# A change to a kernel

A Trainium2 kernel in raw Bass. Each change is traced through the code before it is run; then its result is given, and at the end why.

## The inputs

From the reference program:

~~~python
kernel_name = 'mk_macaron_d1_jaxref_r4_7f045b'
~~~

The reference program's inputs, by name, type and shape:

~~~text
L0_attn_hidden: float32 [8, 1024, 256]
L0_attn_Wk: float32 [64, 256]
L0_attn_Wv: float32 [64, 256]
L0_attn_Wq: float32 [64, 256]
L0_attn_Wo: float32 [256, 64]
L0_attn_ckw: float32 [64, 4]
L0_attn_ckb: float32 [64]
L0_attn_cvw: float32 [64, 4]
L0_attn_cvb: float32 [64]
L0_attn_cqw: float32 [64, 4]
L0_attn_cqb: float32 [64]
L0_attn_mW1: float32 [64, 64]
L0_attn_mW2: float32 [64, 64]
L0_attn_aW: float32 [64, 256]
L0_attn_ab: float32 [64]
L0_attn_eW: float32 [64, 256]
L0_attn_eb: float32 [64]
L0_attn_tW: float32 [64, 256]
L0_attn_tb: float32 [64]
L0_attn_norm_g: float32 [256]
L0_attn_gW: float32 [256, 256]
L0_attn_gb: float32 [256]
L0_ffn_gate_w: float32 [256, 8]
L0_ffn_w1: float32 [8, 256, 1024]
L0_ffn_w2: float32 [8, 1024, 256]
~~~

## The kernel

This version passes the check below. Parts that the changes do not touch are left out, as marked.

~~~python
from contextlib import ExitStack
import concourse.bass as bass
from concourse import mybir
F32 = mybir.dt.float32
F32R = mybir.dt.float32r
BF16 = mybir.dt.bfloat16
I32 = mybir.dt.int32
ALU = mybir.AluOpType
ACT = mybir.ActivationFunctionType
AX = mybir.AxisListType
P = 128
B, S, H = 8, 1024, 256
D = 64
CH = 128
# ... lines 15 to 17 left out
KH = H // P
E, F, CAP = 8, 1024, 320
SLOTS = E * CAP
ST = SLOTS // P
PAIRS = E // 2
PT = ST // PAIRS
# ... lines 24 to 28 left out
TAPS = 4
BW = B * CH
# ... lines 31 to 39 left out
class Router:
    def __init__(self, nc, sems, ctx, ps, t, name, tiles, blocks):
        def sb(n, shape, dt=F32):
            return ctx.enter_context(nc.sbuf_tensor(f"{name}_{n}", shape, dt))
# ... lines 44 to 117 left out
    def hots(self, dve, q):
        v, t, n = self.nc.vector, self.t, self.tiles
        hot, rows, pairs, shape = self.col_hot, self.row_hot, n // 2, [P, n // 2, ST, 2]
# ... lines 121 to 189 left out
class Weights:
    UNITS = ("up", 0), ("up", 1), ("down", 0), ("down", 1)
    def __init__(self, nc, ctx, sems, t, name, rows_dram, passes_before):
        def sb(n, unit, dt):
            shape = [P, KH, F] if unit[0] == "up" else [P, KF, H]
            return ctx.enter_context(nc.sbuf_tensor(f"{name}_{n}_{unit[0]}{unit[1]}", shape, dt))
        self.nc, self.t, self.rows_dram, self.passes_before = nc, t, rows_dram, passes_before
        self.rows = t["rows"]
# ... lines 198 to 231 left out
def experts(nc, sems, ctx, ps, t, name, weights, result_dram, x_copy=None, copied=None, later=None, spent=None):
    def sem(n):
        return sems[n]
    def sb(n, shape, dt=F32):
        return ctx.enter_context(nc.sbuf_tensor(f"{name}_{n}", shape, dt))
    UP, DOWN = Weights.UNITS[0:2], Weights.UNITS[2:4]
    rows, gathered, before = weights.rows, weights.gathered, weights.passes_before * PAIRS
    stats = sb("stats", [P, PT, 6])
    moments = sb("moments", [P, PT, 2])
    rstd = sb("rstd", [P, PT])
# ... lines 242 to 257 left out
    rstd_done = sem("rstd_done")
# ... lines 259 to 280 left out
    with nc.Block() as block:
# ... lines 282 to 308 left out
                nc.gpsimd.tensor_tensor(rstd[:, n], var_eps[:, n], t["minus_half"][:, n], ALU.pow).then_inc(rstd_done, 1)
# ... lines 310 to 457 left out
        def _(act):
# ... lines 459 to 468 left out
            def turned_tiles(g, i, first):
# ... lines 470 to 473 left out
                src = ps[:, i % 2, 0:KH * (n.stop - n.start)].rearrange("p (k c) -> p k c", k=KH)
# ... lines 475 to 514 left out
        def _(pe):
            mm = nc.tensor.matmul
            def passes(dst, high_l, low_l, high_r, low_r, start, stop):
                mm(dst, high_l, high_r, start=start, stop=False)
                mm(dst, high_l, low_r, start=False, stop=False)
                return mm(dst, low_l, high_r, start=False, stop=stop)
# ... lines 521 to 589 left out
def first_route(nc, sems, moe, ctx, ps, t, xT_dram, weights, x_copy, x_copied):
    def sem(n):
        return sems[n]
    def sb(n, shape, dt=F32):
        return ctx.enter_context(nc.sbuf_tensor(f"first_{n}", shape, dt))
# ... lines 595 to 608 left out
    with nc.Block() as block:
# ... lines 610 to 659 left out
        def _(pe):
            mm = nc.tensor.matmul
# ... lines 662 to 693 left out
class AttentionInputs:
    def __init__(self, nc, ctx, sems, t, d):
        def sb(n, shape):
            return ctx.enter_context(nc.sbuf_tensor(f"att_{n}", shape, F32))
# ... lines 698 to 703 left out
        self.w_high, self.w_low = (ctx.enter_context(nc.sbuf_tensor(f"att_w_{n}", [P, KH, 3 * P + H + D], F32R))
# ... lines 705 to 711 left out
        self.x_norm, self.x_res = (t["rows"][:, i * B:(i + 1) * B, :] for i in range(2))
        self.nc, self.x1 = nc, d["x1"]
        self.folded, self.rounded = sems["folded"], sems["rounded"]
# ... lines 715 to 741 left out
def memory_attention(nc, sems, moe, ctx, ps, t, x_dram, out_dram, given):
    def sem(n):
        return sems[n]
    def sb(n, shape, dt=F32):
        return ctx.enter_context(nc.sbuf_tensor(f"att_{n}", shape, dt))
    def two(n, shape):
        return [sb(f"{n}{i}", shape) for i in range(2)]
    HALF = B // 2
    HW = HALF * CH
    w_high, w_low, w_o, mean, x_norm, x_res = (
        given.w_high, given.w_low, given.w_o, given.mean, given.x_norm, given.x_res)
    KV_COLS, QQ_COLS, AE_COLS, GT_COLS = slice(0, P), slice(P, 2 * P), slice(2 * P, 3 * P), slice(3 * P, 3 * P + H + D)
    conv_kv, conv_q, b_ae, b_gt = given.conv_kv, given.conv_q, given.b_ae, given.b_gt
    fold, fold_low = given.one_fold, given.fold_low
    stats, moments, var_eps, rstd = sb("stats", [P, B, 6]), sb("moments", [P, B, 2]), sb("var_eps", [P, B]), sb("rstd", [P, B])
    minus_mean, shift = sb("minus_mean", [P, B]), sb("shift", [P, B])
    xT_high, xT_low = sb("xT_high", [P, KH, BW], F32R), sb("xT_low", [P, KH, BW], F32R)
    raw_kv, raw_q = sb("raw_kv", [P, B, TAPS - 1 + CH]), sb("raw_q", [P, B, TAPS - 1 + CH])
    keep, eta = sb("keep", [P, B, CH]), sb("eta", [P, B, CH])
    mom = sb("mom", [P, B, CH])
    sig_ae = mom[:].rearrange("p b n -> p (b n)")
    carry = sb("carry", [P, B, CH])
    theta_log = sb("theta_log", [P, B, D])
    theta_sum = sb("theta_sum", [P, B])
    lead, idents = sb("lead", [P, B, CH]), sb("idents", [P, B, CH])
    Q, QAB = given.lent[0:2]
    KV = given.lent[2:4]
    P1, M, AB = sb("P1", [P, B, CH]), sb("M", [P, B, CH]), sb("AB", [P, B, CH])
    spare = sb("spare", [P, 1])
    KM, MIX = sb("KM", [P, B, 2, D]), sb("MIX", [P, B, P])
    GATES, ENDS = two("GATES", [P, B, H + D]), two("ENDS", [P, B, 2])
    THETA, KNORM = two("THETA", [P, B]), two("KNORM", [P, B])
    state, read_w = [given.state, sb("state1", [P, B, 3 * D])], given.read_w
    sig_h, hid, slope = sb("sig_h", [P, B, D]), sb("hid", [P, B, D]), sb("slope", [P, B, D])
    hid_m = sb("hid_m", [P, B, 2, D])
    squares = sb("squares", [P, 3, B, D])
    dpre, grad_w1, grad_w2 = sb("dpre", [P, B, D]), sb("grad_w1", [P, B, D]), sb("grad_w2", [P, B, D])
    k_sq = dpre
    nsum = sb("nsum", [P, 3, B])
    n1, n2, n3, n4, n5, factor = (sb(f"n{i}", [P, B]) for i in range(6))
    hid2, hid2_ab = (sb(n, [P, B, CH]) for n in ("hid2", "hid2_ab"))
    sig_h2 = P2 = hid2
    retrieved = sb("retrieved", [P, HALF, CH])
    o_sq = squares[:].rearrange("p a b n -> p (a b n)")[:, 0:HALF * H].rearrange("p (b n) -> p b n", n=H)
# ... lines 786 to 791 stand in the diff
    var_done, n_clipped, powered = sem("var_done"), sem("n_clipped"), sem("powered")
    x_turned, x_turned_copied, x_turned_split = sem("x_turned"), sem("x_turned_copied"), sem("x_turned_split")
    kv_made, kv_copied, q_made, q_copied = sem("kv_made"), sem("kv_copied"), sem("q_made"), sem("q_copied")
    shift_ready = sem("shift_ready")
    kv_conv, q_conv, halo_kv, halo_q = sem("kv_conv"), sem("q_conv"), sem("halo_kv"), sem("halo_q")
    ae_made, ae_sig, rates_made, keep_ready, eta_ready = (sem(n) for n in ("ae_made", "ae_sig", "rates_made", "keep_ready", "eta_ready"))
    mom_ready, carry_ready, m_ready, ab_ready, ends_ready = (sem(n) for n in ("mom_ready", "carry_ready", "m_ready", "ab_ready", "ends_ready"))
    qab_ready, mix_ready = sem("qab_ready"), sem("mix_ready")
    gate_made, gate_read = sem("gate_made"), sem("gate_read")
    t_abs, t_exp, t_ln, t_soft, t_sum, theta_ready = (sem(n) for n in ("t_abs", "t_exp", "t_ln", "t_soft", "t_sum", "theta_ready"))
    k_turned, k_squared, km_ready, knorm_ready = (sem(n) for n in ("k_turned", "k_squared", "km_ready", "knorm_ready"))
# ... lines 803 to 809 left out
    state_made, state_copied, state_turned, w2_copied, gram_made, gram_copied = (
        sem(n) for n in ("state_made", "state_copied", "state_turned", "w2_copied", "gram_made", "gram_copied"))
    o_made, o_squared, o_meaned, o_rs_ready, gated_ready = (sem(n) for n in ("o_made", "o_squared", "o_meaned", "o_rs_ready", "gated_ready"))
    res_loaded, x2_ready, x2_stored, x2_turned, x2_turned_copied = (
# ... lines 814 to 819 stand in the diff
        return a[bass.ds(c, 1), :, :, :].rearrange("o t b h -> t (o b) h")
    loads = given.loads
# ... lines 822 to 827 stand in the diff
    with nc.Block() as block:
        @block.sync
# ... lines 830 to 849 left out
        def _(pool):
            g = nc.gpsimd
            def prep(c, very_first):
                pool.wait_ge(ab_ready, c + 1)
                pool.wait_ge(q_conv, TAPS * c + TAPS)
# ... lines 855 to 857 left out
                g.tensor_tensor(MIX[:, :, 0:D], bc(fold[:].unsqueeze(1), [P, B, D]),
                                bc(AB[:, :, CH - 1:CH], [P, B, D]), ALU.mult).then_inc(mix_ready, 1)
                g.tensor_tensor(MIX[:, :, D:P], bc(fold_low[:].unsqueeze(1), [P, B, D]),
                                bc(carry[:, :, CH - 1:CH], [P, B, D]), ALU.mult).then_inc(mix_ready, 1)
            def hidden(c, par, first):
                pool.wait_ge(ends_ready, c + 1)
                pool.wait_ge(hid_ready, c + 1)
                if not first:
                    pool.wait_ge(state_made, c)
                g.tensor_tensor(hid_m[:], bc(hid[:].unsqueeze(2), [P, B, 2, D]),
                                bc(ENDS[par][:].unsqueeze(3), [P, B, 2, D]), ALU.mult).then_inc(hid_m_ready, 1)
            def setup():
                g.memset(carry[0:D, :, :], 0.0).then_inc(folded, 1)
                g.memset(state[0][D:P, :, :], 0.0).then_inc(folded, 1)
                pool.wait_ge(folded, 7)
            def first_norm(h):
                n = slice(h * HALF, (h + 1) * HALF)
                pool.wait_ge(var_done, h + 1)
                g.tensor_tensor(rstd[:, n], var_eps[:, n], t["minus_half"][:, n], ALU.pow).then_inc(rstd_done, 1)
                pool.wait_ge(rstd_done, h + 1)
                g.tensor_tensor(shift[:, n], minus_mean[:, n], rstd[:, n], ALU.mult).then_inc(shift_ready, 1)
            def norm(c):
                pool.wait_ge(var_done, c + 2)
                g.tensor_tensor(rstd[:], var_eps[:], t["minus_half"][:, 0:B], ALU.pow).then_inc(rstd_done, 1)
                pool.wait_ge(rstd_done, c + 2)
                g.tensor_tensor(shift[:], minus_mean[:], rstd[:], ALU.mult).then_inc(shift_ready, 1)
            def gradient_norm(c):
                pool.wait_ge(n_clipped, c + 1)
                g.tensor_tensor(n5[:], n4[:], t["minus_half"][:, 0:B], ALU.pow).then_inc(powered, 1)
            def output_power(c, h):
                n = slice(h * HALF, (h + 1) * HALF)
                pool.wait_ge(o_meaned, 2 * c + h + 1)
                g.tensor_tensor(o_rs[:, n], o_mean[:, n], t["minus_half"][:, n], ALU.pow).then_inc(o_rs_ready, 1)
            def residual(c, par, h):
                n = slice(h * HALF, (h + 1) * HALF)
                if h == 0:
                    pool.wait_ge(res_loaded, 16 * c + 16)
                pool.wait_ge(gated_ready, 2 * c + h + 1)
                g.tensor_tensor(x_res[:, n, :], x_res[:, n, :], GATES[par][:, n, 0:H], ALU.add).then_inc(x2_ready, 1)
# ... lines 897 to 924 left out
        def _(dve):
            v = nc.vector
            def start():
                v.memset(lead[:], 0.0).then_inc(folded, 1)
                v.memset(eta[:, :, 0:1], 0.0)
                v.memset(keep[:, :, 0:1], 0.0).then_inc(folded, 1)
                v.memset(spare[:], 0.0).then_inc(lg_read, 1)
                v.memset(raw_kv[:, :, 0:TAPS - 1], 0.0).then_inc(halo_kv, 1)
                v.memset(raw_q[:, :, 0:TAPS - 1], 0.0).then_inc(halo_q, 1)
            def moments_of(c, batches):
                for b in batches:
                    v.bn_stats(stats[:, b, :], x_norm[:, b, :]).then_inc(stats_done, 1)
                dve.wait_ge(stats_done, B * c + batches.stop)
                v.memset(spare[:], 0.0)
                for b in batches:
                    v.bn_aggr(moments[:, b, :], stats[:, b, :]).then_inc(moments_done, 1)
                dve.wait_ge(moments_done, B * c + batches.stop)
                n = slice(batches.start, batches.stop)
                v.tensor_scalar(minus_mean[:, n], moments[:, n, 0], -1.0, None, ALU.mult)
# ... lines 944 to 956 stand in the diff
                    n = slice(h * HW, (h + 1) * HW)
                    v.tensor_tensor(xT_low[:, :, n], src, xT_high[:, :, n].bitcast(F32),
                                    ALU.subtract).then_inc(x_turned_split, 1)
            def tap(c, lane, n):
                y, x, w, done = lane
                j = TAPS - 1 - n
                dve.wait_ge(done, TAPS * c + n)
                v.scalar_tensor_tensor(y[:], x[:, :, j:j + CH], w[:, j:j + 1], y[:], ALU.mult,
                                       ALU.add).then_inc(done, 1)
            def convolve_keys(c, par):
                for n in range(1, TAPS):
                    tap(c, (KV[par], raw_kv, conv_kv, kv_conv), n)
                dve.wait_ge(kv_conv, TAPS * c + TAPS)
                v.tensor_copy(raw_kv[:, :, 0:TAPS - 1], raw_kv[:, :, CH:CH + TAPS - 1]).then_inc(halo_kv, 1)
# ... lines 971 to 988 left out
            def momentum_scans(c):
                dve.wait_ge(eta_ready, c + 1)
                dve.wait_ge(folded, 7)
                v.tensor_tensor_scan(run(mom[:]), run(eta[:]), run(idents[:]), 0.0, ALU.mult,
                                     ALU.add).then_inc(mom_ready, 1)
            def carry_scans(c, first):
                if not first:
                    dve.wait_ge(mix_ready, 2 * c)
                v.tensor_tensor_scan(run(carry[D:P, :, :]), run(eta[D:P, :, :]), run(lead[D:P, :, :]), 0.0, ALU.mult,
                                     ALU.add).then_inc(carry_ready, 1)
            def memory_scans(c, very_first):
                dve.wait_ge(keep_ready, c + 1)
                dve.wait_ge(mom_ready, c + 1)
                if not very_first:
                    dve.wait_ge(p2_ready, c)
                    dve.wait_ge(p1_ready, c)
                    dve.wait_ge(hid2_ab_ready, c)
                    dve.wait_ge(mix_ready, 2 * c)
                v.tensor_tensor_scan(run(M[:]), run(keep[:]), run(mom[:]), 0.0, ALU.mult, ALU.add).then_inc(m_ready, 1)
            def decay_scans(c):
                dve.wait_ge(carry_ready, c + 1)
                v.tensor_tensor_scan(run(AB[:]), run(keep[:]), run(carry[:]), 0.0, ALU.mult,
                                     ALU.add).then_inc(ab_ready, 1)
            def ends(c, par, first):
                dve.wait_ge(m_ready, c + 1)
                if not first:
# ... lines 1015 to 1026 stand in the diff
                dve.wait_ge(t_ln, c + 1)
                v.scalar_tensor_tensor(theta_log[:], GATES[par][:, :, H:], 0.0, theta_log[:], ALU.max,
                                       ALU.add).then_inc(t_soft, 1)
                dve.wait_ge(t_soft, c + 1)
                v.tensor_reduce(theta_sum[:], theta_log[:], AX.X, ALU.add).then_inc(t_sum, 1)
                dve.wait_ge(t_sum, c + 1)
                v.tensor_scalar(THETA[par][:], theta_sum[:], -0.1 * 0.2 / D, None, ALU.mult).then_inc(theta_ready, 1)
            def keys(c, par, first):
                dve.wait_ge(k_turned, c + 1)
                dve.wait_ge(ends_ready, c + 1)
                if not first:
                    dve.wait_ge(state_made, c)
                v.tensor_tensor(KM[:], bc(wide(BB)[:, :, 0:D].unsqueeze(2), [P, B, 2, D]),
                                bc(ENDS[par][:].unsqueeze(3), [P, B, 2, D]), ALU.mult).then_inc(km_ready, 1)
            def key_norms(c, par):
                dve.wait_ge(k_squared, c + 1)
                v.tensor_reduce(KNORM[par][:], k_sq[:], AX.X, ALU.add).then_inc(knorm_ready, 1)
            def scores(c):
                dve.wait_ge(qk_made, c + 1)
                v.tensor_tensor(P1[:], wide(A), M[:], ALU.mult).then_inc(p1_ready, 1)
            def hidden(c, first):
                dve.wait_ge(sig_ready, c + 1)
                if not first:
                    dve.wait_ge(hid_m_ready, c)
                v.tensor_tensor(hid[:], wide(C)[:, :, 0:D], sig_h[:], ALU.mult).then_inc(hid_ready, 1)
            def slope_of(c):
                dve.wait_ge(hid_ready, c + 1)
                v.scalar_tensor_tensor(slope[:], sig_h[:], 1.0, hid[:], ALU.subtract, ALU.mult).then_inc(tmp_ready, 1)
                dve.wait_ge(tmp_ready, c + 1)
                v.tensor_tensor(slope[:], sig_h[:], slope[:], ALU.subtract).then_inc(slope_ready, 1)
            def residual(c):
                dve.wait_ge(res_made, c + 1)
                dve.wait_ge(slope_ready, c + 1)
                v.tensor_tensor(dpre[:], wide(C)[:, :, D:P], slope[:], ALU.mult).then_inc(dpre_ready, 1)
            def gradient_norms(c, par):
                dve.wait_ge(squared, 3 * c + 3)
                v.tensor_reduce(nsum[:], squares[:], AX.X, ALU.add).then_inc(nsum_ready, 1)
                dve.wait_ge(nsum_ready, c + 1)
                dve.wait_ge(knorm_ready, c + 1)
# ... lines 1066 to 1071 left out
            def gradients(c, par):
                dve.wait_ge(powered, c + 1)
                dve.wait_ge(theta_ready, c + 1)
                v.scalar_tensor_tensor(factor[:], n5[:], 1.0, THETA[par][:], ALU.min, ALU.mult).then_inc(small, 1)
                dve.wait_ge(small, 4 * c + 4)
                v.tensor_tensor(grad_w1[:], dpre[:], bc(factor[:].unsqueeze(2), [P, B, D]),
                                ALU.mult).then_inc(grad_w1_ready, 1)
                v.tensor_tensor(grad_w2[:], wide(C)[:, :, 0:D], bc(factor[:].unsqueeze(2), [P, B, D]),
                                ALU.mult).then_inc(grad_w2_ready, 1)
# ... lines 1081 to 1086 left out
            def second_scores(c, par):
                dve.wait_ge(hh_made, c + 1)
                dve.wait_ge(hid2_ab_ready, c + 1)
                v.tensor_tensor(P2[:], wide(DD), M[:], ALU.mult).then_inc(p2_ready, 1)
            def output_mean(c, h):
                n = slice(h * HALF, (h + 1) * HALF)
                dve.wait_ge(o_squared, B * c + HALF * (h + 1))
                v.tensor_scalar(o_mean[:, n], o_sum[:, n], 1.0 / H, EPS, ALU.mult, ALU.add).then_inc(o_meaned, 1)
            def gated_output(c, par, h, src=DD):
                dve.wait_ge(o_rs_ready, 2 * c + h + 1)
                src = src.rearrange("p a (b n) -> p (a b) n", n=H)
                for b in range(HALF):
                    bb = h * HALF + b
                    last = v.scalar_tensor_tensor(GATES[par][:, bb, 0:H], src[:, b, :], o_rs[:, bb:bb + 1],
                                                  GATES[par][:, bb, 0:H], ALU.mult, ALU.mult)
                last.then_inc(gated_ready, 1)
            def logits(c):
                dve.wait_ge(lg_turned, c + 1)
                v.tensor_copy(t["logits"][:].rearrange("p (b c) e -> p b c e", c=NCH)[:, :, bass.ds(c, 1), :],
                              C[:, 1, 2 * P:4 * P].rearrange("p (b o w) -> p b o w", o=1, w=GATE_COLS)[:, :, :, 0:E]
                              ).then_inc(lg_read, 1)
# ... lines 1108 to 1118 stand in the diff
                gradients(c, par)
                if norm_too:
                    stats_of(c + 2)
# ... lines 1122 to 1142 left out
                if not last:
                    scores(c + 1)
                    key_norms(c + 1, 1 - par)
                    hidden(c + 1, False)
                gated_output(c, par, 0)
                if last:
                    output_mean(c, 1)
                    gated_output(c, par, 1, A)
                    dve.wait_ge(gated_ready, 2 * c + 2)
                    v.tensor_tensor(x_res[:, HALF:B, :], x_res[:, HALF:B, :], GATES[par][:, HALF:B, 0:H],
                                    ALU.add).then_inc(x2_late, 1)
# ... lines 1154 to 1173 stand in the diff
                step(i * 2 + 2, 0, False, False)
            step(NCH - 3, 1, False, False)
            step(NCH - 2, 0, False, False, norm_too=False)
# ... lines 1177 to 1179 left out
        def _(act):
            s = nc.scalar
            def turned(c, first, load=True):
                if not first:
                    act.wait_ge(gate_made, 4 * c)
                for h, src in enumerate((A, BB)):
                    act.wait_ge(x_turned, 2 * c + h + 1)
                    if h and load:
                        act.dma_start(x_norm[:], step_of(x_v, c + 1)).then_inc(x_loaded, 16)
                    s.copy(xT_high[:, :, h * HW:(h + 1) * HW], src).then_inc(x_turned_copied, 1)
            def logits(c):
                act.wait_ge(lg_made, c + 1)
                s.copy(along[:].rearrange("p h c -> p (h c)"), C[:, 1, 0:2 * CH]).then_inc(lg_along, 1)
            def normalise_batches(batches):
                for b in batches:
                    s.activation(x_norm[:, b, :], x_norm[:, b, :], ACT.Identity, bias=shift[:, b:b + 1],
                                 scale=rstd[:, b:b + 1]).then_inc(x_normed, 1)
            def normalise(c):
# ... lines 1198 to 1206 stand in the diff
                s.copy(raw_kv[:, :, TAPS - 1:], wide(A)).then_inc(kv_copied, 1)
            def last_tap(c, par, first):
                if not first:
                    act.wait_ge(hh_made, c - 1)
                act.wait_ge(kv_copied, c + 1)
                s.activation(KV[par][:], raw_kv[:, :, TAPS - 1:], ACT.Identity, bias=conv_kv[:, TAPS:TAPS + 1],
                             scale=conv_kv[:, TAPS - 1:TAPS]).then_inc(kv_conv, 1)
# ... lines 1214 to 1220 stand in the diff
                act.wait_ge(q_copied, c + 1)
                s.activation(Q[:], raw_q[:, :, TAPS - 1:], ACT.Identity, bias=conv_q[:, TAPS:TAPS + 1],
                             scale=conv_q[:, TAPS - 1:TAPS]).then_inc(q_conv, 1)
            def sigmoids(c, first):
                act.wait_ge(ae_made, c + 1)
                if not first:
                    act.wait_ge(ends_ready, c)
# ... lines 1228 to 1238 stand in the diff
            def thetas(c, par, first):
                act.wait_ge(gate_read, 4 * c + 4)
                if not first:
                    act.wait_ge(t_sum, c)
                s.activation(theta_log[:], GATES[par][:, :, H:], ACT.Abs).then_inc(t_abs, 1)
                act.wait_ge(t_abs, c + 1)
                s.activation(theta_log[:], theta_log[:], ACT.Exp, scale=-1.0).then_inc(t_exp, 1)
                act.wait_ge(t_exp, c + 1)
                s.activation(theta_log[:], theta_log[:], ACT.Ln, bias=1.0).then_inc(t_ln, 1)
            def keys(c, first, final=False):
                if final:
                    act.wait_ge(k_turned, c + 1)
                else:
                    act.wait_ge(km_ready, c + 1)
                if not first:
                    act.wait_ge(grad_w1_ready, c)
                s.activation(k_sq[:], wide(BB)[:, :, 0:D], ACT.Square).then_inc(k_squared, 1)
            def hidden(c, first):
                act.wait_ge(pre_made, c + 1)
                if not first:
                    act.wait_ge(slope_ready, c)
                s.activation(sig_h[:], wide(C)[:, :, 0:D], ACT.Sigmoid).then_inc(sig_ready, 1)
            def hidden_turned(c, par, first):
                act.wait_ge(hid_turned, c + 1)
                s.copy(KV[par][0:D, :, :], wide(C)[0:D, :, :]).then_inc(hid_turned_copied, 1)
                if not first:
                    output_norms(c - 1, first, 1)
                    act.wait_ge(o_squared, B * c)
                s.activation(squares[:, 0, :, :], hid[:], ACT.Square).then_inc(squared, 1)
            def gradients(c):
                act.wait_ge(dpre_ready, c + 1)
                s.activation(squares[:, 1, :, :], wide(C)[:, :, 0:D], ACT.Square).then_inc(squared, 1)
                s.activation(squares[:, 2, :, :], dpre[:], ACT.Square).then_inc(squared, 1)
            def second_hidden(c):
                act.wait_ge(pre2_made, c + 1)
                s.activation(sig_h2[:], wide(DD), ACT.Sigmoid).then_inc(sig2_ready, 1)
            def retrieve(c):
                act.wait_ge(ret_made, c + 1)
                s.copy(retrieved[:], paired).then_inc(ret_copied, 1)
# ... lines 1278 to 1283 left out
            def new_turned(n):
                act.wait_ge(state_turned, n + 1)
                s.mul(read_w[D:P, :, D:P], wide(C)[D:P, :, 0:D], -1.0).then_inc(w2_copied, 1)
            def new_gram(n):
                act.wait_ge(gram_made, n + 1)
                s.copy(read_w[0:D, :, D:P],
                       C[0:D, 0, :].rearrange("p (b n) -> p b n", n=D)).then_inc(gram_copied, 1)
            def output_norms(c, first, h, src=DD):
                act.wait_ge(o_made, 2 * c + h + 1)
                if h or not first:
                    act.wait_ge(o_squared, B * c + HALF * h)
                if h == 0 and not first:
                    act.wait_ge(o_meaned, 2 * c)
                o = src.rearrange("p a (b n) -> p (a b) n", n=H)
                for b in range(HALF):
                    bb = h * HALF + b
                    s.activation(o_sq[:, b, :], o[:, b, :], ACT.Square,
                                 accum_out=o_sum[:, bb:bb + 1]).then_inc(o_squared, 1)
            def result_turned(c, h, src=DD):
                act.wait_ge(x2_turned, 2 * c + h + 1)
                s.copy(x2T[:, :, h * HW:(h + 1) * HW], src).then_inc(x2_turned_copied, 1)
# ... lines 1305 to 1312 stand in the diff
                    result_turned(c - 1, 0)
                if not last:
                    last_tap(c + 1, 1 - par, first)
                    q_projection(c + 1, False)
# ... lines 1317 to 1334 left out
                if not last:
                    thetas(c + 1, 1 - par, False)
                    keys(c + 1, False, final)
# ... lines 1338 to 1357 stand in the diff
                step(i * 2 + 2, 0, False, False)
            step(NCH - 3, 1, False, False)
            step(NCH - 2, 0, False, False, load=False, final=True)
            step(NCH - 1, 1, False, True, load=False)
            result_turned(NCH - 1, 0, BB)
            result_turned(NCH - 1, 1, DD)
            logits(NCH - 1)
        @block.tensor
        def _(pe):
# ... lines 1367 to 1374 stand in the diff
                            last = nc.tensor.transpose(dst[:, k, b * CH:(b + 1) * CH],
                                                       x_norm[:, h * HALF + b, k * P:(k + 1) * P], t["ident"][:])
                    last.then_inc(x_turned, 1)
            def passes(dst, high_l, low_l, high_r, low_r, start, stop):
                mm(dst, high_l, high_r, start=start, stop=False)
                mm(dst, high_l, low_r, start=False, stop=False)
                return mm(dst, low_l, high_r, start=False, stop=stop)
            def project_half(h, dst, cols):
                n = slice(h * HW, (h + 1) * HW)
# ... lines 1384 to 1387 left out
            def project(c, dst, cols, done):
                for h in range(2):
                    last = project_half(h, dst, cols)
                last.then_inc(done, 1)
            def kv_projection(c):
                pe.wait_ge(x_turned_split, 2 * c + 2)
                project(c, A, KV_COLS, kv_made)
            def q_projection(c, dst=BB):
# ... lines 1396 to 1425 stand in the diff
                last.then_inc(k_turned, 1)
            def score(par, dst):
# ... lines 1428 to 1436 stand in the diff
                pe.wait_ge(gate_read, 4 * c + 4)
                score(par, A)
            def hidden(c, par, first):
                pe.wait_ge(kv_conv, TAPS * c + TAPS)
                pe.wait_ge(gram_copied, c + 1)
                if not first:
                    pe.wait_ge(state_copied, 2 * c)
                    pe.wait_ge(lg_read, c)
                for b in range(B):
                    last = mm(wide(C)[:, b, 0:D], KV[par][0:D, b, :], state[par][0:D, b, 0:D], start=True, stop=True)
                last.then_inc(pre_made, 1)
            def hidden_turned(c):
                pe.wait_ge(consts, 16 * len(loads))
                pe.wait_ge(hid_ready, c + 1)
                for b in range(B):
                    last = nc.tensor.transpose(wide(C)[0:D, b, :], hid[:, b, :], t["ident"][:])
                last.then_inc(hid_turned, 1)
            def residual(c, par):
                pe.wait_ge(hid_turned_copied, c + 1)
                pe.wait_ge(gram_copied, c + 1)
                for b in range(B):
                    last = mm(wide(C)[:, b, :], KV[par][:, b, :], read_w[:, b, :], start=True, stop=True)
                last.then_inc(res_made, 1)
# ... lines 1460 to 1485 left out
            def new_state(c, par):
# ... lines 1487 to 1490 left out
                for b in range(B):
                    dst = wide(C)[:, b, :]
# ... lines 1493 to 1539 left out
            def logit_products(c, halves=(0, 1)):
                for h in halves:
                    pe.wait_ge(x2_turned_copied, 2 * c + h + 1)
                    for k in range(KH):
                        for j in range(HALF):
                            cols = slice(j * GATE_COLS, (j + 1) * GATE_COLS)
                            n = slice((h * HALF + j) * CH, (h * HALF + j + 1) * CH)
                            last = mm(C[cols, 1, h * CH:(h + 1) * CH], t["gate_c"][:, k, :], x2T[:, k, n],
                                      start=(k == 0), stop=(k == KH - 1))
                if 1 in halves:
                    last.then_inc(lg_made, 1)
            def logit_turn(c):
                pe.wait_ge(lg_along, c + 1)
# ... lines 1553 to 1568 stand in the diff
                    turn_result(c - 1, 0)
                if not last:
                    q_projection(c + 1)
# ... lines 1572 to 1583 left out
                pe.wait_ge(kv_copied, c + 2)
# ... lines 1585 to 1596 left out
                gates(c + 1, (0, 1))
                retrieve(c, par)
                gates(c + 1, (2, 3))
                outputs(c, 0)
# ... lines 1601 to 1624 stand in the diff
                step(i * 2 + 2, 0, False, False)
            step(NCH - 1, 1, False, True)
            last_turn_result(NCH - 1)
# ... lines 1628 to 1630 left out
def build(nc, d):
    with ExitStack() as sems, ExitStack() as first_sems, ExitStack() as whole:
        def keep(n, shape, dt=F32):
            return whole.enter_context(nc.sbuf_tensor(n, shape, dt))
        ps = whole.enter_context(nc.psum_tensor("ps", [P, 8, 512], F32))
# ... lines 1636 to 1650 left out
        first = Semaphores(nc, first_sems, "first_")
# ... lines 1652 to 1709 left out
~~~

## The check

Each version is built for the chip and then run in the instruction-level simulator with its race detector on. The run must end, and the outputs must be finite and agree with the reference within bounds. A version can fail by a data race, a semaphore race, a deadlock, NaN or inf, wrong values, a read of memory that it has not written, or a refusal by the build. The simulator fills memory that was never written with NaN and refuses most reads of bytes that still belong to an earlier tile.

## Change 1, to the kernel above

~~~diff
--- before.py
+++ after.py
@@ -786,6 +786,7 @@
     o_sum, o_mean, o_rs = sb("o_sum", [P, B]), sb("o_mean", [P, B]), sb("o_rs", [P, B])
     x2T = given.x2T
     along = sb("along", [P, 2, P])
+    unread = sb("unread", [P, 1])
     consts, folded, rounded = sem("consts"), sem("folded"), sem("rounded")
     x_loaded, x_loaded_late = sem("x_loaded"), sem("x_loaded_late")
     stats_done, moments_done, rstd_done, x_normed = sem("stats_done"), sem("moments_done"), sem("rstd_done"), sem("x_normed")
@@ -814,6 +815,7 @@
         sem(n) for n in ("res_loaded", "x2_ready", "x2_stored", "x2_turned", "x2_turned_copied"))
     lg_made, lg_along, lg_turned, lg_read = sem("lg_made"), sem("lg_along"), sem("lg_turned"), sem("lg_read")
     x2_late = sem("x2_late")
+    x_normed_late = sem("x_normed_late")
     x_v = x_dram.rearrange("(b c t) h -> c t b h", b=B, t=CH)
     out_v = out_dram.rearrange("(b c t) h -> c t b h", b=B, t=CH)
     def step_of(a, c):
@@ -822,6 +824,7 @@
     A, BB, C, DD = (ps[:, 2 * i:2 * i + 2, :] for i in range(4))
     def wide(pair):
         return pair.rearrange("p a (b n) -> p (a b) n", n=CH)
+    FIRST_GATES = BB, A, DD, BB
     paired = DD[:, 0, :].rearrange("p (s n) -> p s n", n=CH)
     def pair_of(s):
         return [(slice(q * D, (q + 1) * D), s // 2 * HALF + 2 * q + s % 2) for q in range(2)]
@@ -944,13 +947,17 @@
                 v.tensor_scalar(var_eps[:, n], moments[:, n, 1], LN_EPS, None, ALU.add).then_inc(var_done, 1)
             def stats_of(c):
                 dve.wait_ge(x_loaded, 16 * c + 16)
-                dve.wait_ge(x_normed, B * c)
+                dve.wait_ge(x_normed, B * c - HALF)
                 moments_of(c, range(B))
             def first_stats():
                 dve.wait_ge(x_loaded, 16)
                 moments_of(0, range(0, HALF))
                 dve.wait_ge(x_loaded_late, 16)
                 moments_of(0, range(HALF, B))
+                dve.wait_ge(rstd_done, 2)
+                for b in range(HALF, B):
+                    v.tensor_scalar(x_norm[:, b, :], x_norm[:, b, :], moments[:, b, 0:1], rstd[:, b:b + 1], ALU.subtract,
+                                    ALU.mult).then_inc(x_normed_late, 1)
             def split_turned(c):
                 for h, src in enumerate((A, BB)):
                     dve.wait_ge(x_turned_copied, 2 * c + h + 1)
@@ -1015,12 +1022,12 @@
                     dve.wait_ge(hid_m_ready, c - 1)
                 v.tensor_copy(ENDS[par][:, :, 0:1], M[:, :, CH - 1:CH])
                 v.tensor_copy(ENDS[par][:, :, 1:2], mom[:, :, CH - 1:CH]).then_inc(ends_ready, 1)
-            def gates(c, par, pairs, first):
+            def gates(c, par, pairs, first, first_chunk=False):
                 if not first:
                     dve.wait_ge(x2_ready, 2 * c - 2)
                 for i in pairs:
                     dve.wait_ge(gate_made, 4 * c + i + 1)
-                    src = A if i % 2 else BB
+                    src = FIRST_GATES[i] if first_chunk else A if i % 2 else BB
                     v.tensor_tensor(GATES[par][:, 2 * i:2 * i + 2, :], src[:, :, 0:H + D],
                                     bc(b_gt[:].unsqueeze(1), [P, 2, H + D]), ALU.add).then_inc(gate_read, 1)
             def thetas(c, par):
@@ -1108,11 +1115,10 @@
             def step(c, par, first, last, norm_too=True):
                 if not last:
                     split_turned(c + 1)
-                slope_of(c)
-                if not first:
+                if not first:
+                    slope_of(c)
                     output_mean(c - 1, 1)
-                residual(c)
-                if not first:
+                    residual(c)
                     gated_output(c - 1, 1 - par, 1)
                 gradient_norms(c, par)
                 thetas(c, par)
@@ -1154,20 +1160,22 @@
             start()
             first_stats()
             split_turned(0)
+            convolve_keys(0, 0)
             stats_of(1)
-            convolve_keys(0, 0)
+            momentum_scans(0)
+            gates(0, 0, (0, 1), True, True)
+            hidden(0, True)
+            gates(0, 0, (2, 3), True, True)
+            slope_of(0)
+            memory_scans(0, True)
+            carry_scans(0, True)
+            residual(0)
             convolve_queries(0)
-            momentum_scans(0)
-            carry_scans(0, True)
-            gates(0, 0, (0, 1), True)
-            memory_scans(0, True)
             decay_scans(0)
             ends(0, 0, True)
-            gates(0, 0, (2, 3), True)
             keys(0, 0, True)
+            scores(0)
             key_norms(0, 0)
-            scores(0)
-            hidden(0, True)
             step(0, 0, True, False)
             with dve.Fori(0, NCH // 2 - 2) as i:
                 step(i * 2 + 1, 1, False, False)
@@ -1198,9 +1206,8 @@
                 act.wait_ge(shift_ready, c + 2)
                 normalise_batches(range(B))
             def first_normalise():
-                for h in range(2):
-                    act.wait_ge(shift_ready, h + 1)
-                    normalise_batches(range(h * HALF, (h + 1) * HALF))
+                act.wait_ge(shift_ready, 1)
+                normalise_batches(range(0, HALF))
             def kv_projection(c):
                 act.wait_ge(halo_kv, c + 1)
                 act.wait_ge(kv_made, c + 1)
@@ -1214,7 +1221,7 @@
             def q_projection(c, very_first):
                 act.wait_ge(halo_q, c + 1)
                 act.wait_ge(q_made, c + 1)
-                s.copy(raw_q[:, :, TAPS - 1:], wide(A if very_first else BB)).then_inc(q_copied, 1)
+                s.copy(raw_q[:, :, TAPS - 1:], wide(C if very_first else BB)).then_inc(q_copied, 1)
                 if not very_first:
                     act.wait_ge(qab_ready, c)
                     act.wait_ge(qk_made, c)
@@ -1228,11 +1235,12 @@
                 s.activation(sig_ae, (BB if first else A).rearrange("p a n -> p (a n)"), ACT.Sigmoid,
                              bias=b_ae[:, 0:1]).then_inc(ae_sig, 1)
             def rates(c, first):
+                src = DD if first else BB
                 act.wait_ge(rates_made, 2 * c + 1)
                 if not first:
                     act.wait_ge(ab_ready, c)
-                s.activation(carry[0:D, :, 0:1], wide(BB)[0:D, :, 0:1], ACT.Copy, bias=1.0, scale=-0.1)
-                s.activation(keep[:, :, 1:], wide(BB)[:, :, 1:], ACT.Copy, bias=1.0, scale=-0.1).then_inc(keep_ready, 1)
+                s.activation(carry[0:D, :, 0:1], wide(src)[0:D, :, 0:1], ACT.Copy, bias=1.0, scale=-0.1)
+                s.activation(keep[:, :, 1:], wide(src)[:, :, 1:], ACT.Copy, bias=1.0, scale=-0.1).then_inc(keep_ready, 1)
                 act.wait_ge(rates_made, 2 * c + 2)
                 s.activation(lead[D:P, :, 0:1], wide(A)[D:P, :, 0:1], ACT.Copy, bias=0.05, scale=0.9)
                 s.activation(eta[:, :, 1:], wide(A)[:, :, 1:], ACT.Copy, bias=0.05, scale=0.9).then_inc(eta_ready, 1)
@@ -1305,8 +1313,9 @@
             def step(c, par, first, last, load=True, final=False):
                 if not last:
                     turned(c + 1, False, load)
-                hidden_turned(c, par, first)
-                gradients(c)
+                if not first:
+                    hidden_turned(c, par, first)
+                    gradients(c)
                 if not last:
                     kv_projection(c + 1)
                 if not first:
@@ -1338,20 +1347,23 @@
                     hidden(c + 1, False)
                 if last:
                     output_norms(c, first, 1, A)
+            s.activation(unread[:], t["minus_half"][:, 0:1], ACT.Sigmoid)
             s.copy(idents[:], bc(t["ident"][:].unsqueeze(1), [P, B, CH])).then_inc(folded, 1)
             new_turned(0)
-            new_gram(0)
             first_normalise()
             turned(0, True)
+            new_gram(0)
             kv_projection(0)
             last_tap(0, 0, True)
             sigmoids(0, True)
             q_projection(0, True)
+            rates(0, True)
+            hidden(0, True)
+            hidden_turned(0, 0, True)
             normalise(1)
-            rates(0, True)
+            thetas(0, 0, True)
+            gradients(0)
             keys(0, True)
-            thetas(0, 0, True)
-            hidden(0, True)
             step(0, 0, True, False)
             with act.Fori(0, NCH // 2 - 2) as i:
                 step(i * 2 + 1, 1, False, False)
@@ -1367,8 +1379,10 @@
             mm = nc.tensor.matmul
             def turn_x(c, first):
                 for h, dst in enumerate((A, BB)):
-                    pe.wait_ge(x_normed, B * c + HALF * (h + 1))
-                    if not first:
+                    if first:
+                        pe.wait_ge(x_normed_late if h else x_normed, HALF)
+                    else:
+                        pe.wait_ge(x_normed, B * c + HALF * h)
                         pe.wait_ge(p1_ready if h == 0 else knorm_ready, c)
                     for b in range(HALF):
                         for k in range(KH):
@@ -1396,30 +1410,31 @@
                 project(c, dst, QQ_COLS, q_made)
             def ae_projection(c, dst=A):
                 project(c, dst, AE_COLS, ae_made)
-            def rates(c):
+            def rates(c, first=False):
                 pe.wait_ge(ae_sig, c + 1)
-                pe.wait_ge(q_copied, c + 1)
+                pe.wait_ge(kv_copied if first else q_copied, c + 1)
                 for h in range(2):
                     n = slice(h * HW, (h + 1) * HW)
-                    for dst, rows in ((BB, slice(0, D)), (A, slice(D, P))):
+                    for dst, rows in ((DD if first else BB, slice(0, D)), (A, slice(D, P))):
                         last = mm(dst[:, h, :], mean[rows, :], sig_ae[rows, n], start=True, stop=True)
                 last.then_inc(rates_made, 2)
+            def gate_pair(c, i, dst):
+                for j in range(2):
+                    b = 2 * i + j
+                    n = slice(b * CH, (b + 1) * CH)
+                    for k in range(KH):
+                        last = passes(dst[:, j, 0:H + D], xT_high[:, k, n], xT_low[:, k, n],
+                                      w_high[:, k, GT_COLS], w_low[:, k, GT_COLS], k == 0, k == KH - 1)
+                last.then_inc(gate_made, 1)
             def gates(c, pairs):
                 for i in pairs:
-                    dst = A if i % 2 else BB
                     if i == 0:
                         pe.wait_ge(keep_ready, c + 1)
                     elif i == 1:
                         pe.wait_ge(eta_ready, c + 1)
                     else:
                         pe.wait_ge(gate_read, 4 * c + i - 1)
-                    for j in range(2):
-                        b = 2 * i + j
-                        n = slice(b * CH, (b + 1) * CH)
-                        for k in range(KH):
-                            last = passes(dst[:, j, 0:H + D], xT_high[:, k, n], xT_low[:, k, n],
-                                          w_high[:, k, GT_COLS], w_low[:, k, GT_COLS], k == 0, k == KH - 1)
-                    last.then_inc(gate_made, 1)
+                    gate_pair(c, i, A if i % 2 else BB)
             def turn_keys(par, dst):
                 for b in range(B):
                     last = nc.tensor.transpose(wide(dst)[:, b, :], KV[par][:, b, :], t["ident"][:])
@@ -1428,9 +1443,9 @@
                 for b in range(B):
                     last = mm(wide(dst)[:, b, :], KV[par][0:D, b, :], Q[0:D, b, :], start=True, stop=True)
                 last.then_inc(qk_made, 1)
-            def keys(c, par):
+            def keys(c, par, first=False):
                 pe.wait_ge(kv_conv, TAPS * c + TAPS)
-                pe.wait_ge(gate_read, 4 * c + 3)
+                pe.wait_ge(gate_read, 4 * c + (4 if first else 3))
                 turn_keys(par, BB)
             def queries(c, par):
                 pe.wait_ge(q_conv, TAPS * c + TAPS)
@@ -1553,16 +1568,16 @@
                 for h in range(2):
                     last = nc.tensor.transpose(C[:, 1, (2 + h) * P:(3 + h) * P], along[:, h, :], t["ident"][:])
                 last.then_inc(lg_turned, 1)
-            def unread_products(n, bank=1):
+            def unread_products(n, bank=1, dst=C):
                 for i in range(n):
-                    mm(C[:, bank, :], w_high[:, 0, 0:P], w_high[:, 0, 0:512], start=True, stop=True)
+                    mm(dst[:, bank, :], w_high[:, 0, 0:P], w_high[:, 0, 0:512], start=True, stop=True)
             def step(c, par, first, last):
                 if not last:
                     turn_x(c + 1, False)
-                hidden_turned(c)
-                if not first:
+                if not first:
+                    hidden_turned(c)
                     outputs(c - 1, 1)
-                residual(c, par)
+                    residual(c, par)
                 if not last:
                     kv_projection(c + 1)
                 if not first:
@@ -1601,24 +1616,35 @@
                 keys(c + 1, 1 - par)
                 queries(c + 1, 1 - par)
                 hidden(c + 1, 1 - par, False)
+            pe.wait_ge(rounded, 2)
+            unread_products(8, 0)
             pe.wait_ge(consts, 16 * len(loads))
             pe.wait_ge(folded, 7)
             turn_state(state[0])
+            unread_products(5, 1, DD)
             gram(0)
             turn_x(0, True)
-            pe.wait_ge(rounded, 2)
             pe.wait_ge(x_turned_split, 1)
             project_half(0, A, KV_COLS)
             pe.wait_ge(x_turned_split, 2)
             project_half(1, A, KV_COLS).then_inc(kv_made, 1)
             ae_projection(0, BB)
-            pe.wait_ge(kv_copied, 1)
-            q_projection(0, A)
-            rates(0)
-            gates(0, range(4))
-            keys(0, 0)
+            pe.wait_ge(gram_copied, 1)
+            q_projection(0, C)
+            rates(0, True)
+            gate_pair(0, 0, FIRST_GATES[0])
+            pe.wait_ge(eta_ready, 1)
+            gate_pair(0, 1, FIRST_GATES[1])
+            pe.wait_ge(q_copied, 1)
+            hidden(0, 0, True)
+            pe.wait_ge(keep_ready, 1)
+            gate_pair(0, 2, FIRST_GATES[2])
+            pe.wait_ge(gate_read, 1)
+            gate_pair(0, 3, FIRST_GATES[3])
+            hidden_turned(0)
+            residual(0, 0)
+            keys(0, 0, True)
             queries(0, 0)
-            hidden(0, 0, True)
             step(0, 0, True, False)
             with pe.Fori(0, NCH // 2 - 1) as i:
                 step(i * 2 + 1, 1, False, False)
~~~

### Trace

1. The hunks, in order.
 - `unread` [P,1] and the semaphore `x_normed_late` are new. `FIRST_GATES = BB, A, DD, BB` names PSUM pairs.
 - DVE: `stats_of` waits on `B * c - HALF`. `first_stats` normalises batches 4 to 7 of `x_norm` itself. `gates` takes its source from `FIRST_GATES`. In `step`, `slope_of` and `residual` are skipped when first, and the prologue is reordered.
 - ACT: `first_normalise` covers only batches 0 to 3. `q_projection` reads C and `rates` reads DD when first. In `step`, `hidden_turned` and `gradients` are skipped when first. The prologue is reordered.
 - PE: `turn_x` gets new counts. `rates`, `gate_pair` and `keys` get first-chunk forms, `unread_products` takes a `dst`, and the prologue is reordered so that `hidden_turned(0)` and `residual(0, 0)` precede `keys(0, 0, True)`.

2. Counts on `x_normed`. Chunk 0 now adds 4 and every later chunk adds 8, so the total after chunk c is 8c + 4. `turn_x(c)` waits on `B * c + HALF * h`. For c = 1 that is 8 and 12, the ends of its halves; for c = 7 it is 56 and 60, with the total ending at 60. `stats_of(1)` waits for 4 and `stats_of(2)` for 12, both the full total of the chunk before. The counts agree.

3. Late normalise. DVE reads `moments[:, b, 0:1]` after its `moments_done` wait for 8, and `rstd[:, 4:8]` after `rstd_done` 2. PE waits for `x_normed_late` 4 before transposing into BB. ACT's DMA overwrites `x_norm` only after `x_turned` 2. The late writes are covered.

4. What did the old count also order? Before the change, `stats_of(1)` waited for `x_normed` 8, and ACT's second half had waited for `shift_ready` 2. Pool's `first_norm(1)` issues the pow that increments `rstd_done` to 2. It then waits for that and runs `g.tensor_tensor(shift[:, n], minus_mean[:, n], rstd[:, n], ALU.mult).then_inc(shift_ready, 1)`, reading `minus_mean[:, 4:8]`. In `stats_of(1)`, `moments_of` runs `v.tensor_scalar(minus_mean[:, n], ...)` over columns 0 to 7. Does anything still put Pool's read first?

5. Paths into that DVE write.
 - `x_normed` 4 carries only `shift_ready` 1.
 - `rstd_done` 2 is raised by the pow, one instruction before the read.
 - `x_loaded` 32 comes from ACT's DMA after `x_turned` 2, which rests on `x_normed_late`, hence again on `rstd_done` 2.
 - `split_turned(0)` and `convolve_keys(0, 0)` rest on PE and ACT work.
 - `normalise(1)` waits for `shift_ready` 3, too late to help.
 No printed wait on this path needs `shift_ready` 2. The engines are unsynchronised except by semaphores, as the Trainium skill's architecture page says. Pool reads and DVE writes `minus_mean[:, 4:8]` with nothing between them. The one reservation is that Pool's main sequence is left out: if `setup()` ran after `first_norm(1)`, its `folded` increments might carry an order through PE.

6. PSUM in the new prologue.
 - The eight unread products go to C bank 0, before `turn_state` on the same queue. Five more go to DD bank 1.
 - `q_projection(0, C)` waits for `gram_copied` 1, after ACT's read of C.
 - `rates` writes DD and A after `kv_copied` 1 and `ae_sig` 1.
 - Gate pair 0 takes BB after `ae_sig`, pair 1 takes A after `eta_ready`, pair 2 takes DD after `keep_ready`, and pair 3 takes BB after `gate_read` 1.
 - PE `hidden` takes C after `q_copied` 1.
 - `keys` rewrites BB after `gate_read` 4.
 Each reuse has its reader's semaphore.

7. Deadlock check. PE's `hidden(0)` needs `kv_conv` 4, which DVE gives before `stats_of(1)`. ACT's `hidden` follows `rates`. DVE's `hidden` follows gate pairs 0 and 1, which PE issued before its own `hidden`. PE's `hidden_turned` follows pair 3, which needs only `gate_read` 1. ACT's `thetas` needs `gate_read` 4, which DVE reaches without ACT's `gradients`. No cycle shows.

8. Contents of `KV[0]`. ACT's `hidden_turned` runs `s.copy(KV[par][0:D, :, :], wide(C)[0:D, :, :])`, replacing the keys with the turned hidden values. PE's `residual(0, 0)` waits for that copy, and only then does `keys(0, 0, True)` transpose `KV[0]` and `queries` score `KV[par][0:D, b, :]` against Q. In later chunks keys and scores are issued before `hidden_turned`. Chunk 0 therefore takes hidden values for keys: ordered, finite and wrong.

9. The alias `k_sq = dpre`. ACT's `keys(0, True)` now follows `gradients(0)`, so its Square overwrites `dpre` after `residual(0)` filled it. DVE's `gradients` in `step(0, ...)` later multiplies `dpre` into `grad_w1`. That gradient is also wrong.

10. Remaining pieces. `unread` is only a destination, and its source `t["minus_half"]` is also what Pool reads in this block with no wait printed. The printed lines do not show its writer. `rounded` 2 now precedes the first read of `w_high`, as those products need.

11. Weighing. Steps 8 and 9 make the final numbers wrong on every schedule, but wrong numbers show only when outputs are compared. Step 5 leaves two accesses to `minus_mean` unordered during the start of chunk 0, which a race detector meets before any comparison. The forecast is a data race on `minus_mean[:, 4:8]`, with wrong values as the runner-up should Pool's unseen order happen to cover it.

Verdict before the run: it fails with a data race (chance of passing: 4 in 100).

### Result

The version failed with a data race.

~~~text
RaceCondition: Single-core race (core 0)
WRITE(att_minus_mean) without proper synchronization with prior op READ(att_minus_mean) which is Pool instruction #59, but this WRITE is only synchronized with Pool instructions through #58.
Prior Instruction I-2801 :  PL TensorTensor wait:S[att_rstd_done]>=2 out=[dt.float32@att_shift_set+4:[[8, 128], [1, 4]]] in=[dt.float32@att_minus_mean_set+4:[[8, 128], [1, 4]], dt.float32@att_rstd_set+4:[[8, 128], [1, 4]]] op=AluOpType.mult  update:S[att_shift_ready]++1
Current Instruction I-3063 : DVE TensorScalarPtr wait:S[att_moments_done]>=16 out=[dt.float32@att_minus_mean_set:[[8, 128], [1, 8]]] in=[dt.float32@att_moments_set:[[16, 128], [2, 8]], -1] op0=AluOpType.mult reverse0=False op1=AluOpType.bypass reverse1=False apply_transpose=False is_tensor_scalar_addr=False is_scalar_tensor_tensor=False is_tensor_tensor_scan=False negate_second_output=False 
~~~

## Trying a fix

Step 5 found it: READ #59 (I-2801) is Pool's second shift product; WRITE I-3063 knows Pool only through #58, the pow behind `rstd_done` 2. DVE needs `shift_ready` 2. Steps 8 and 9 need keys and scores before `hidden_turned(0)`, and `k_sq` spent before `residual(0)`.

~~~diff
--- before.py
+++ after.py
@@ -955,5 +955,5 @@
                 dve.wait_ge(x_loaded_late, 16)
                 moments_of(0, range(HALF, B))
-                dve.wait_ge(rstd_done, 2)
+                dve.wait_ge(shift_ready, 2)
                 for b in range(HALF, B):
                     v.tensor_scalar(x_norm[:, b, :], x_norm[:, b, :], moments[:, b, 0:1], rstd[:, b:b + 1], ALU.subtract,
@@ -1170,5 +1170,4 @@
             memory_scans(0, True)
             carry_scans(0, True)
-            residual(0)
             convolve_queries(0)
             decay_scans(0)
@@ -1177,4 +1176,5 @@
             scores(0)
             key_norms(0, 0)
+            residual(0)
             step(0, 0, True, False)
             with dve.Fori(0, NCH // 2 - 2) as i:
@@ -1363,6 +1363,6 @@
             normalise(1)
             thetas(0, 0, True)
+            keys(0, True)
             gradients(0)
-            keys(0, True)
             step(0, 0, True, False)
             with act.Fori(0, NCH // 2 - 2) as i:
@@ -1642,8 +1642,8 @@
             pe.wait_ge(gate_read, 1)
             gate_pair(0, 3, FIRST_GATES[3])
+            keys(0, 0, True)
+            queries(0, 0)
             hidden_turned(0)
             residual(0, 0)
-            keys(0, 0, True)
-            queries(0, 0)
             step(0, 0, True, False)
             with pe.Fori(0, NCH // 2 - 1) as i:
~~~

`shift_ready` 2 follows Pool's read and, through its wait, the pow; the third increment needs a later `var_done`. PE now reads the keys before ACT replaces them, and DVE fills `dpre` after `key_norms(0, 0)`. The new risk is deadlock: `q_conv` 4, `km_ready`, `k_squared`, `res_made` and `dpre_ready` form a chain without a cycle. Left-out lines could still hide a race, so passing is likely but not sure. Chance of passing: 77 in 100.

The patched version failed with a data race.

~~~text
RaceCondition: Single-core race (core 0)
WRITE(att_dpre) without proper synchronization with prior op READ(att_dpre) which is DVE instruction #464, but this WRITE is only synchronized with DVE instructions through #462.
Prior Instruction I-3105 : DVE TensorReduce wait:S[att_k_squared]>=1 out=[dt.float32@att_KNORM0_set:[[8, 128], [1, 8]]] in=[dt.float32@att_dpre_set:[[512, 128], [64, 8], [1, 64]]] op=AluOpType.add axis=AxisListType.X  update:S[att_knorm_ready]++1
Current Instruction I-3108 : DVE TensorTensor wait:S[att_slope_ready]>=1 out=[dt.float32@att_dpre_set:[[512, 128], [1, 512]]] in=[dt.float32@ps_set+2112:[[4096, 128], [128, 8], [1, 64]], dt.float32@att_slope_set:[[512, 128], [1, 512]]] op=AluOpType.mult  update:S[att_dpre_ready]++1
~~~

### A second try, on top of the first

The first fault is gone: the run names `minus_mean` no more, and the new message concerns the first patch's own reordering, which fell short. READ I-3105, #464, is the TensorReduce of `key_norms(0, 0)`, which reads `dpre` under its alias `k_sq`. WRITE I-3108 is the TensorTensor of `residual(0)`, which fills `dpre`. Both run on DVE, but the write knows DVE only through #462. Its waits, `res_made` 1 and `slope_ready` 1, were raised without the reduce, and program order on DVE does not count as completion here. In later chunks a whole step lies between the two. The write needs the reduce's own increment, `knorm_ready` 1. The wait belongs between the two calls: put inside `residual`, it would also touch every later step.

~~~diff
--- before.py
+++ after.py
@@ -1176,4 +1176,5 @@
             scores(0)
             key_norms(0, 0)
+            dve.wait_ge(knorm_ready, 1)
             residual(0)
             step(0, 0, True, False)
~~~

The reduce raises `knorm_ready` to 1 as it completes, so DVE's write of `dpre` now follows the read. The reduce was issued before the wait, so no cycle arises, and the next increment comes from `key_norms(1, ...)`, issued after the wait. ACT's Square is already covered by `k_squared` 1. Another pair in the reordered prologue or in left-out lines may still be unordered, but the exposed alias is closed, so passing is likely. Chance of passing: 80 in 100.

The patched version passed the check.

The run confirms that the check now passes; no run tested steps 8 and 9 alone, nor a chip the patched version. Both reported pairs are now ordered. The last wait gives the detector the order it asks for; both accesses to `dpre` are on DVE's one queue, and no run shows that a chip would let the later write overtake the reduce's read. The patch gives up part of the early start: PE's `hidden(0, 0, True)` stays where the change put it, but `hidden_turned(0)`, `residual(0, 0)` and DVE's `residual(0)` wait behind keys and scores. The last try's "In later chunks a whole step lies between the two" is false: `key_norms(c + 1, 1 - par)` comes near the end of one step and `residual` near the start of the next.

## Why change 1 failed

A write by one engine must be synchronised with another engine's earlier read of the same bytes, even one whose result goes unused; the rule comes from the message. Before the change ACT's second half waited for `shift_ready` 2, and `stats_of(1)` waited for `x_normed` 8, so the chain held the write back.

The second message gives the same rule within one engine: issue order on DVE alone did not count, and the write had to come behind a wait or an explicit drain that covers the read, here a wait on the read's own increment. Before the change, PE's `turn_x(1)` waited for `knorm_ready` 1 before `split_turned(1)` could run, and `residual(0)` came after that. Change 1 moved `residual(0)` in front of that chain; the first patch put it back behind `key_norms(0, 0)`, but still in front of the chain.

On a chip (not run) the Trainium skill calls unsynchronised access a real hazard, but in the printed code a wrong product lands in `shift[:, 4:8]`, which `norm(1)` overwrites before `normalise(1)` reads it. This race alone would then spoil no output.

The trace in hindsight. The forecast was right. Step 5 decided it, and its doubt about the left-out Pool sequence is settled: whatever stands there gives no order. Step 10's remark on `minus_half` rested on left-out lines, and the runs raised nothing there. The faults of steps 8 and 9 follow from the printed order but never reached comparison. The patched version has neither: keys and scores precede `hidden_turned(0)`, and `k_sq` is spent before `residual(0)` fills `dpre`.

To carry over. When work moves to another engine and a wait is lowered to match, list every access the old wait ordered through the chain, including reads whose result is no longer used. A semaphore raised by the instruction before a read does not cover that read. The same list is due when a change or a repair moves a call on one engine.
